# A change to a kernel

A Trainium2 kernel in raw Bass. Each change is traced through the code before it is run; then its result is given, and at the end why.

## The inputs

From the reference program:

~~~python
kernel_name = 'mk_gnn_resnorm_d4_gnn_r32_20a787'
~~~

The reference program's inputs, by name, type and shape:

~~~text
x: float32 [6250, 64]
src: int32 [100000]
dst: int32 [100000]
edge_attr_32: float32 [100000, 32]
edge_type_2: int32 [100000]
L0_gnn_relation_emb: float32 [2, 64]
L0_gnn_att_w: float32 [128, 1]
L0_gnn_att_b: float32 [1]
L0_gnn_W_w: float32 [64, 64]
L0_gnn_W_b: float32 [64]
L1_gnn_W_std: float32 [64, 64]
L1_gnn_a_src_std: float32 [64]
L1_gnn_a_dst_std: float32 [64]
L1_gnn_b_std: float32 [64]
L1_gnn_W_skip: float32 [128, 64]
L1_gnn_a_src_skip: float32 [64]
L1_gnn_a_dst_skip: float32 [64]
L1_gnn_b_skip: float32 [64]
L2_gnn_Wq: float32 [64, 64]
L2_gnn_bq: float32 [64]
L2_gnn_Wk: float32 [64, 64]
L2_gnn_bk: float32 [64]
L2_gnn_Wf: float32 [64, 64]
L2_gnn_bf: float32 [64]
L3_gnn_Wq: float32 [3, 64, 64]
L3_gnn_Wk: float32 [3, 64, 64]
L3_gnn_Wv: float32 [3, 64, 64]
L3_gnn_Wo: float32 [3, 64, 64]
L3_gnn_We: float32 [3, 32, 4]
L3_gnn_Wem: float32 [3, 160, 32]
L3_gnn_bem: float32 [3, 32]
L3_gnn_gn: float32 [3, 64]
L3_gnn_bn: float32 [3, 64]
L3_gnn_ge: float32 [3, 32]
L3_gnn_be: float32 [3, 32]
~~~

## The kernel

This version passes the check below. Parts that the changes do not touch are left out, as marked.

~~~python
from contextlib import ExitStack, contextmanager
import math
import numpy as np
import concourse.bass as bass
from concourse import mybir
F32 = mybir.dt.float32
I32 = mybir.dt.int32
BF16 = mybir.dt.bfloat16
ALU = mybir.AluOpType
ACT = mybir.ActivationFunctionType
AX = mybir.AxisListType
P = 128
N, E, D, DE, NH = 6250, 100000, 64, 32, 4
C = -(-N // P)
NP = P * C
K = 28
CHUNKS = 28
KT = K * CHUNKS
EP = P * KT
LOOPS = CHUNKS // 2
BIG = 1.0e30
REP = 4
# ... lines 23 to 44 left out
def words(shapes):
    return sum(math.prod(shape[1:]) for shape in shapes.values())
# ... lines 47 to 70 left out
    def signals(self, names, pairs="", prefix=""):
# ... lines 72 to 74 left out
    def sbuf(self, name, shape, dtype=F32):
        return self.ctx.enter_context(scratch(self.nc, name, shape, dtype))
# ... lines 77 to 84 left out
def phase(nc):
    with ExitStack() as ctx:
# ... lines 87 to 89 left out
        with nc.Block(no_gpsimd_drain=True) as block:
            @block.gpsimd
            def _(gp):
# ... lines 93 to 104 left out
    return bass.IndirectOffsetOnAxis(ap=ap, axis=0)
def bc(ap, n):
    return ap.unsqueeze(len(ap.shape)).to_broadcast([*ap.shape, n])
def mid(ap, n):
    return ap.unsqueeze(1).to_broadcast([ap.shape[0], n, ap.shape[1]])
def flat(ap):
    return ap.rearrange("p a b -> p (a b)")
# ... lines 112 to 114 left out
def start_tiles():
# ... lines 116 to 118 left out
    return (work, later), (halves, dict(pairs=[P, 2, K, P]))
def start(nc, g, a):
    with phase(nc) as ph:
        tables, hots = start_tiles()
        work, later = ph.shared("work", *tables)
# ... lines 124 to 129 stand in the diff
        layer0_edges(nc, g, a, ph, banks, later, ready)
def prepare(nc, g, a, ph, banks, tiles, halves, b_rows):
    s = ph.signals("dst_loaded loaded hist_done dve_link pool_link pe_done zeros_set zeroed b_zeroed acc_zeroed ready "
                   "first_rows firsts_ready keys_set keys_turned keys_stored", "onehot_ready onehot_used", prefix="start_")
    dst_i, lo_i, src_i, typ_i, kpos = (tiles[n].bitcast(I32) for n in "dst_i lo_i src_i typ_i kpos".split())
    dst_f, lo_f, hi_f, work = (tiles[n] for n in "dst_f lo_f hi_f work".split())
    lo_i, src_i, typ_i, kpos = (x[:, 0:KT] for x in (lo_i, src_i, typ_i, kpos))
    lo_f, hi_f, work = (x[:, 0:KT] for x in (lo_f, hi_f, work))
# ... lines 138 to 144 left out
    hi_b = ph.sbuf("hi_b", [P, KT], BF16)
    zero_hot = ph.sbuf("zero_hot", [P, P], BF16)
    zeros = ph.sbuf("zeros", [P, 1568])
    empty = ph.sbuf("empty", [1, 72])
    count = ph.sbuf("count", [P, C])
# ... lines 150 to 164 stand in the diff
    def _(sp):
        sp.dma_start(dst_i, a["dst_ext"]).then_inc(s["dst_loaded"], 16)
        sp.dma_start(src_i, a["src_pad"]).then_inc(s["loaded"], 16)
        sp.dma_start(typ_i, a["type_pad"]).then_inc(s["loaded"], 16)
        sp.dma_start(g.x[:], node_rows(a["x_pad"])).then_inc(s["loaded"], 16)
        sp.dma_start(gat_wT[:], a["gat_wT"]).then_inc(s["loaded"], 16)
        sp.dma_start(gat_a[:], a["gat_a"]).then_inc(s["loaded"], 16)
        sp.dma_start(g.gat_w[:, 0, 0:D], a["gat_w_skip"]).then_inc(s["loaded"], 16)
# ... lines 173 to 181 stand in the diff
        act.dma_start(g.d_b64[0:EP, :].rearrange("(p k) w -> p (k w)", p=P).rearrange("p (r x) -> p r x", x=1568),
                      mid(zeros[:], KT * D // 1568)).then_inc(s["b_zeroed"], 16)
        for r in range(REP):
            act.dma_start(g.d_acc[r][0:2 * NP, :].rearrange("(p k) w -> p (k w)", p=P)
                          .rearrange("p (r x) -> p r x", x=1568),
                          mid(zeros[:], 2 * C * D // 1568)).then_inc(s["acc_zeroed"], 16)
            act.dma_start(g.d_acc[r][2 * NP:, :], zeros[:, 0:D]).then_inc(s["acc_zeroed"], 16)
        act.dma_start(g.d_b1[0:EP, :].rearrange("(p k) w -> p (k w)", p=P), zeros[:, 0:KT]).then_inc(s["zeroed"], 16)
        n = 1
        for d in (g.d_b1, g.d_b64, g.d_b96):
            act.dma_start(d[EP:EP + 2 * K, :], zeros[0:2 * K, 0:d.shape[1]]).then_inc(s["zeroed"], 16)
            n += 1
        for d in (g.d_e66, g.d_e72):
            w = d.shape[1]
            act.dma_start(d[EP + 1:, :], zeros[:, 0:w]).then_inc(s["zeroed"], 16)
# ... lines 197 to 199 left out
        act.wait_ge(s["acc_zeroed"], 16 * 2 * REP)
        act.wait_ge(s["zeroed"], 16 * n)
    @block.gpsimd
    def _(gp):
        gp.iota(iota_i[:], [[1, P]], base=0, channel_multiplier=0).then_inc(s["pool_link"], 1)
        gp.iota(pcol_i[:], [[0, 1]], base=0, channel_multiplier=1).then_inc(s["pool_link"], 1)
        gp.iota(ncol_i[:], [[P, C]], base=0, channel_multiplier=1).then_inc(s["pool_link"], 1)
        gp.iota(row_i[:], [[1, C]], base=0, channel_multiplier=C).then_inc(s["pool_link"], 1)
        gp.iota(kpos, [[1, KT]], base=0, channel_multiplier=KT).then_inc(s["pool_link"], 1)
        gp.wait_ge(s["dst_loaded"], 16)
        for k in range(K):
            gp.indirect_dma_start(b_rows[:, 0, k, :], None, g.d_x[:, :],
                                  offset(dst_i[:, 1 + k:2 + k])).then_inc(s["first_rows"], 16)
        gp.wait_ge(s["first_rows"], 16 * K)
    @block.vector
    def _(v):
        link = Link(v, s["dve_link"])
# ... lines 217 to 231 left out
        with v.Fori(0, LOOPS) as t:
            for b in range(2):
                cols = bass.ds((2 * t + b) * K, K)
                v.wait_ge(s["onehot_used"][b], t + 1)
                nc.vector.tensor_tensor(lo_hot[:, b], iota_w[:], mid(lo_b[:, cols], P), ALU.is_equal)
                nc.vector.tensor_tensor(hi_hot[:, b], iota_w[:, 0:C, :], mid(hi_b[:, cols], C),
                                        ALU.is_equal).then_inc(s["onehot_ready"][b], 1)
# ... lines 239 to 249 left out
        nc.vector.tensor_copy(sums[:, 0], count[:]).then_inc(s["ready"], 1)
# ... lines 251 to 267 left out
        def table_row(out, ids, lo, lo_f, hi_f):
            link(nc.vector.tensor_scalar(lo, ids, P - 1, None, ALU.bitwise_and))
            link(nc.vector.tensor_tensor(hi_f, ids, lo, ALU.subtract))
            link(nc.vector.tensor_scalar(lo_f, lo, float(C), None, ALU.mult))
            link(nc.vector.scalar_tensor_tensor(out, hi_f, 1.0 / P, lo_f, ALU.mult, ALU.add))
# ... lines 273 to 291 stand in the diff
        link(nc.vector.tensor_scalar(g.cut[:], g.same[:, 0:KT], -1.0, BIG, ALU.add, ALU.mult))
        link(nc.vector.tensor_tensor(work[:], dst_f[:, 2:KT + 2], dst_f[:, 1:KT + 1], ALU.is_equal))
# ... lines 294 to 303 left out
        nc.vector.tensor_scalar(bnd[:, 5:6], bnd[:, 4:5], -1.0, BIG, ALU.add, ALU.mult).then_inc(s["ready"], 1)
# ... lines 305 to 309 left out
    def _(pe):
# ... lines 311 to 314 left out
        with pe.Fori(0, LOOPS) as t:
            for b in range(2):
                pe.wait_ge(s["onehot_ready"][b], t + 1)
                for k in range(K):
                    mm = nc.tensor.matmul(ps_hist[:, 0:C], lo_hot[:, b, :, k], hi_hot[:, b, :, k],
                                          start=False, stop=False)
                mm.then_inc(s["onehot_used"][b], 1)
        nc.tensor.matmul(ps_hist[:, 0:C], zero_hot[:], zero_hot[:, 0:C],
                         start=False, stop=True).then_inc(s["hist_done"], 1)
# ... lines 324 to 331 stand in the diff
                         start=True, stop=True)
        nc.tensor.matmul(ps_w[:, 0:2], gat_wT[:, 0:2 * D], gat_a[:, 0:2], start=True, stop=True)
# ... lines 334 to 336 left out
def layer0_edges(nc, g, a, ph, banks, tiles, ready):
    BANK = 8
    SG = [(k, min(k + BANK, K)) for k in range(0, K, BANK)]
    KG = [(k, k + 4) for k in range(0, K, 4)]
# ... lines 341 to 345 left out
    b_rows, pairs, earlier, sums = (tiles[n] for n in "b_rows pairs earlier sums".split())
    b_f = ph.sbuf("b_f", [P, 2, D, K])
# ... lines 348 to 354 left out
    prod = ph.sbuf("prod", [P, C, D])
    rel_prod = ph.sbuf("rel_prod", [P, D])
    rel = ph.sbuf("rel", [P, 2])
    dot = ph.sbuf("dot", [P, C])
# ... lines 359 to 365 left out
    def _(sp):
# ... lines 367 to 369 left out
        with sp.Fori(0, LOOPS) as t:
            for b in range(2):
                cols = bass.ds((2 * t + b) * K, K)
# ... lines 373 to 375 left out
    def _(v):
# ... lines 377 to 380 left out
        pre = Link(v, s["spread_link"], 1)
# ... lines 382 to 394 left out
        with v.Fori(0, LOOPS) as t:
            for b in range(2):
                chunk = 2 * t + b
                link = Link(v, s["dve_link"], chunk * LINKS)
                cols = bass.ds(chunk * K, K)
# ... lines 400 to 412 left out
                for f0, f1 in SPREAD:
                    part = flat(b_f[:, b, f0:f1, :])
# ... lines 415 to 434 left out
    def _(pe):
        for b in range(2):
            pe.sem_inc(s["pairs_used"][b], 1)
        with pe.Fori(0, LOOPS) as t:
            for b in range(2):
                chunk = 2 * t + b
                pe.wait_ge(s["keys_f"], chunk + 1)
                for i, (k0, k1) in enumerate(KG):
                    if i >= 2:
                        pe.wait_ge(s["pairs_ready"], len(KG) * chunk + i - 1)
                    for k in range(k0, k1):
                        mm = nc.tensor.matmul(ps_key[i % 2][:, (k - k0) * P:(k - k0 + 1) * P],
# ... lines 447 to 452 left out
                for i, (k0, k1) in enumerate(SG):
                    for k in range(k0, k1):
                        mm = nc.tensor.matmul(ps_sum[:, i, (k - k0) * D:(k - k0 + 1) * D],
# ... lines 456 to 458 left out
    def _(act):
# ... lines 460 to 482 left out
    def _(gp):
        for b in range(2):
            for r in range(REP):
                gp.dma_start(prime[0:1, REP * b + r:REP * b + r + 1], g.d_x[0:1, 0:1]).then_inc(added[b][r], 16)
        gp.wait_ge(ready["b_zeroed"], 16)
        gp.wait_ge(ready["firsts_ready"], 1)
        gp.wait_ge(ready["loaded"], 16 * 7)
# ... lines 490 to 492 left out
        gp.wait_ge(ready["acc_zeroed"], 16 * 2 * REP)
        with gp.Fori(0, LOOPS) as t:
            for b in range(2):
# ... lines 496 to 498 left out
                for k in range(K):
                    r = k % REP
                    if k >= REP:
                        gp.wait_ge(added[b][r], 16 * (PER * t + k // REP + 1))
# ... lines 503 to 507 left out
        for r in range(REP):
            for b in range(2):
                gp.wait_ge(added[b][r], 16 * (PER * LOOPS + 1))
        gp.wait_ge(s["x_spread"], 16 * C)
# ... lines 512 to 537 stand in the diff
    return nc.vector.tensor_copy(out[:, width:width + heads], maxima)
def edges(nc, g, ph, banks, rows, tiles, ready, kind, a=None, update=False, clear=None):
    H = NH if kind == "multi" else 1
    FZ = D + H
    R = FZ + H
    table = {"gat": g.d_t66, "dot": g.d_t128, "multi": g.d_t160 if update else g.d_t128}[kind]
    TW = table.shape[1]
# ... lines 545 to 547 left out
    BW = spread.shape[1]
    seed0 = D + 1 if kind == "gat" else 0
    states = g.d_e72 if kind == "multi" else g.d_e66
    multi = kind == "multi"
    EW = DE if multi else 1
    G4 = K // 4
    HALVES = ((0, 4), (4, G4))
    turns = 2 if update else 1
    MR = min(BW, MASK_ROWS)
    PARTS = BW // MR
    PW = MR
    HF = D // H
    if multi:
        FR = HF // 2
        SCANS = [(h * HF + f, h * HF + f + FR, h * FR) for h in range(H) for f in range(0, HF, FR)]
    else:
        FR = FZ // 2 + 1
# ... lines 565 to 572 stand in the diff
                   "states_half tails_wide tails_turned join_link tails_shifted tails_exp tails_joined tails_given "
# ... lines 574 to 581 stand in the diff
    logits = ph.sbuf("logits", [P, H, K])
    factors = ph.sbuf("factors", [P, 2, H, K])
    first_f = ph.sbuf("first_f", [P, H])
# ... lines 585 to 603 stand in the diff
    keep = flat(ps_keep)[:, 0:(H * FR if multi else FR) * K].rearrange("p (f k) -> p f k", k=K)
    ps_t, ps_b = banks[:, 3, 0:2 * P], banks[:, 3, 2 * P:2 * P + 2 * FZ]
    norm = ps_em.rearrange("p a x -> p (a x)")[:, 0:K * DE].rearrange("p (k f) -> p k f", f=DE)
    def e_columns(b, q):
        return e_rows[:, b, 4 * q:4 * q + 4, :].rearrange("p k f -> p (k f)")
    block = ph.now
    def pairs(eng, body):
        with eng.Fori(0, LOOPS - 1 if X else LOOPS) as t:
            for b in range(2):
                body(t, b, True)
        if X:
# ... lines 615 to 621 stand in the diff
            sp.dma_start(w_e[:], a["w_e"]).then_inc(s["loaded"], 16)
            if update:
                sp.dma_start(w_em[:], a["w_em"]).then_inc(s["loaded"], 16)
                sp.dma_start(gs[:], a["e_norm"].partition_broadcast(P)).then_inc(s["loaded"], 16)
        for n in range(1, AHEAD + 4 if X else 1):
            if n > 2:
                sp.wait_ge(s["hot_made"], X * (n - 2))
            sp.dma_start(keys[:, n % 2], step_keys(n)).then_inc(s["keys_loaded"][n % 2], 16)
        if clear is not None:
            sp.wait_ge(s["zeros_set"], 1)
        sp.wait_ge(ready["spread_done"], 16 * C)
        for c in range(2):
            if c:
                sp.wait_ge(s["b_turned"], c)
            sp.dma_start(b_rows[:], edge_rows(spread)[:, c * K:c * K + K, :]).then_inc(s["b_loaded"], 16)
        def one(t, b, more):
            chunk = 2 * t + b
            cols = bass.ds(chunk * K, K)
            if multi:
                if update:
                    sp.wait_ge(s["e_stored"][b], 16 * (t + 1))
                sp.sem_inc(s["sp_steps"], 1)
                sp.dma_start(e_rows[:, b], edge_rows(g.d_edge)[:, cols, :]).then_inc(s["e_loaded"][b], 16)
            sp.wait_ge(s["b_turned"], chunk + 2)
            sp.dma_start(b_rows[:], edge_rows_after(spread, 2 * K)[:, cols, :]).then_inc(s["b_loaded"], 16)
            if X and more:
                sp.sem_inc(s["sp_steps"], 1)
                sp.wait_ge(s["hot_made"], X * (chunk + AHEAD + 2))
                sp.dma_start(keys[:, b], step_keys(chunk + AHEAD + 4)).then_inc(s["keys_loaded"][b], 16)
            if clear is not None:
                sp.dma_start(edge_rows(clear)[:, cols, :], zeros[:]).then_inc(s["e_stored"][b], 16)
            if kind == "dot":
                sp.dma_start(edge_rows(g.d_edge)[:, cols, :],
                             edge_rows(a["edge_pad"])[:, cols, :]).then_inc(s["e_stored"][b], 16)
# ... lines 656 to 663 left out
    def _(gp):
# ... lines 665 to 682 left out
    def _(act):
# ... lines 684 to 704 left out
        def one(t, b, more):
            chunk = 2 * t + b
            cols = bass.ds(chunk * K, K)
            if not update:
                act.wait_ge(s["spread_done"], (PARTS + 1) * (chunk + 1))
                widen_mask((chunk + 1) * K)
            if multi and not update:
                turn_e(chunk)
            if update:
                act.wait_ge(s["pre_ready"], chunk + 1)
                nc.scalar.activation(norm, norm, ACT.Gelu_apprx_tanh).then_inc(s["gelu_done"], 1)
                act.wait_ge(s["centred"], chunk + 1)
                nc.scalar.activation(sq[:], norm, ACT.Square).then_inc(s["squared"], 1)
                act.wait_ge(s["var_ready"], chunk + 1)
                nc.scalar.activation(stat[:, 1], stat[:, 1], ACT.Sqrt).then_inc(s["rooted"], 1)
                turn_e(2 * chunk + 1)
                act.wait_ge(s["e_ready"][b], t + 1)
                act.dma_start(edge_rows(g.d_edge)[:, cols, :], e_rows[:, b]).then_inc(s["e_stored"][b], 16)
            if update:
                act.wait_ge(s["spread_done"], (PARTS + 1) * (chunk + 2))
                widen_mask((chunk + 2) * K)
            act.wait_ge(s["logits_done"], chunk + 1)
            nc.scalar.activation(weights, factors[:, 1], ACT.Exp)
            if multi:
                nc.scalar.activation(keep_z[:, :, 1:], factors[:, 0, :, 1:], ACT.Exp)
            nc.scalar.activation(first_f[:], factors[:, 0, :, 0], ACT.Exp).then_inc(s["exps_done"], 1)
            for h in range(H):
                wide = nc.scalar.activation(keep[:, h * FR:(h + 1) * FR, 1:], mid(factors[:, 0, h, 1:], FR), ACT.Exp)
            wide.then_inc(s["factors_wide"], 1)
            if update:
                turn_e(2 * chunk + 2)
            act.wait_ge(s["spread_done"], (PARTS + 1) * (chunk + 1) + 1)
            turn_b(chunk + 2, b)
            act.wait_ge(s["stored"][b], 16 * (t + 1))
            act.wait_ge(s["states_half"], chunk + 1)
            nc.scalar.copy(state[:, b, :, 0:FA], values[:, b, 0:FA, :].rearrange("p f k -> p k f"))
            act.wait_ge(s["states_done"], chunk + 1)
            nc.scalar.copy(state[:, b, :, FA:], values[:, b, FA:, :].rearrange("p f k -> p k f")).then_inc(s["states_turned"], 1)
            act.wait_ge(s["states_turned"], chunk + 3)
            act.dma_start(edge_rows(states)[:, cols, :], state[:, b]).then_inc(s["stored"][b], 16)
        pairs(act, one)
        act.wait_ge(s["tails_shifted"], 1)
        nc.scalar.activation(flat(fac[:]), flat(fac[:]), ACT.Exp).then_inc(s["tails_exp"], 1)
        for b in range(2):
            act.wait_ge(s["stored"][b], 16 * (LOOPS + 1))
            if update:
# ... lines 751 to 769 stand in the diff
                for b in range(2):
                    columns(2 * t + b + AHEAD + 3, 1 - b)
        def join_tails():
            pe.wait_ge(s["tails_wide"], 1)
            nc.tensor.transpose(ps_t[0:FZ, 0:P], g.tail[:, 0:FZ], g.ident[:])
            nc.tensor.transpose(ps_t[0:FZ, P:2 * P], wide[:], g.ident[:]).then_inc(s["tails_turned"], 1)
            pe.wait_ge(s["tails_joined"], 1)
            nc.tensor.transpose(ps_b[:, 0:FZ], sm[:, 0:P], g.ident[0:FZ, 0:FZ])
            nc.tensor.transpose(ps_b[:, FZ:2 * FZ], mx[:, 0:P], g.ident[0:FZ, 0:FZ]).then_inc(s["tails_given"], 1)
# ... lines 779 to 781 left out
        pe.wait_ge(s["loaded"], 16 * (3 if update else 1))
        def turn(n, b):
            for half, (q0, q1) in enumerate(HALVES):
                if half:
                    pe.wait_ge(s["e_copied"], 2 * n + 1)
                for q in range(q0, q1):
                    mm = nc.tensor.transpose(ps_eT[:, (q - q0) * P:(q - q0 + 1) * P],
                                             e_columns(b, q), g.ident[:])
                mm.then_inc(s["e_turned"], 1)
        def old_product(chunk, b, round_, again=True):
            pe.wait_ge(s["e_loaded"][b], 16 * (round_ + 1))
            turn(2 * chunk, b)
            if again:
                pe.wait_ge(s["pre_ready"], chunk)
            for q in range(G4):
                if q % 4 == 0:
                    pe.wait_ge(s["e_copied"], 4 * chunk + q // 4 + 1)
                mm = nc.tensor.matmul(ps_em[:, q // 4, (q % 4) * P:(q % 4 + 1) * P], e_T[:, q, :],
                                      w_em[:], start=True, stop=True)
# ... lines 801 to 836 stand in the diff
                                        bc(member[:, i], TW), ALU.mult).then_inc(s["cols_taken"], 1)
            v.wait_ge(s["cols_taken"], X * n)
            link(nc.vector.tensor_reduce(out, found.rearrange("p x c w -> p x w c"), AX.X, ALU.add))
        for b in range(2):
            nc.vector.tensor_copy(idx[:, b], g.src[:, b * K:b * K + K]).then_inc(s["idx_ready"][b], 1)
# ... lines 842 to 856 stand in the diff
            nc.vector.memset(zeros[:], 0.0).then_inc(s["zeros_set"], 1)
        nc.vector.memset(maxima[:], -BIG)
        nc.vector.memset(values[:, 1], 0.0)
        nc.vector.memset(keep[:, :, 0:1], 0.0)
        if multi:
# ... lines 862 to 865 left out
        v.sem_inc(s["we_read"], 1)
# ... lines 867 to 869 left out
        def spread_part(chunk, b, start, i, before):
# ... lines 871 to 877 left out
            part = flat(b_f[:, b, i * PW:(i + 1) * PW, :])
            mask = ps_same[:, 0:PW * K]
            nc.vector.tensor_tensor_scan(part, mask, part, 0.0, ALU.mult, ALU.add).then_inc(s["spread_done"], 1)
        for i in range(PARTS):
# ... lines 882 to 888 stand in the diff
            G, B, V = rows[:, b], b_f[:, b].rearrange("p f k -> p k f"), values[:, b]
            cut_c = g.cut[:, bass.ds(chunk * K, K)]
            def spread_next(i):
                spread_part(chunk + 1, 1 - b, (chunk + 1) * K, i, b_f[:, b, :, K - 1])
            v.wait_ge(s["spread_done"], (PARTS + 1) * (chunk + 1))
            v.wait_ge(s["gathered"][b], 16 * (KG * (t + 1) - (X * AHEAD if b == 0 else 0)))
            nc.vector.tensor_copy(idx[:, b], g.src[:, bass.ds((chunk + 2) * K, K)]).then_inc(s["idx_ready"][b], 1)
            if update:
# ... lines 897 to 902 left out
                v.wait_ge(s["e_product"], chunk + 1)
                nc.vector.tensor_tensor(norm, pre[:], norm, ALU.add).then_inc(s["pre_ready"], 1)
# ... lines 905 to 913 left out
                nc.vector.tensor_scalar(stat[:, 1], stat[:, 1], 1.0 / DE, 1e-5, ALU.mult, ALU.add).then_inc(s["var_ready"], 1)
# ... lines 915 to 919 left out
                nc.vector.tensor_tensor(e, norm, mid(gs[:, 1], K), ALU.add).then_inc(s["e_ready"][b], 1)
# ... lines 921 to 947 left out
            nc.vector.tensor_tensor(factors[:, 0], factors[:, 0], maxima[:, :, 1:], ALU.subtract).then_inc(s["logits_done"], 1)
# ... lines 949 to 961 left out
            before = values[:, 1 - b, 0:FZ, K - 1]
# ... lines 963 to 972 left out
            for f0, f1, m in SCANS:
                last = nc.vector.tensor_tensor_scan(flat(V[:, f0:f1, :]), flat(keep[:, m:m + f1 - f0, :]),
                                                    flat(V[:, f0:f1, :]), 0.0, ALU.mult, ALU.add)
                if f1 == FA:
                    last.then_inc(s["states_half"], 1)
            last.then_inc(s["states_done"], 1)
            v.wait_ge(s["states_done"], chunk + 1)
# ... lines 980 to 986 stand in the diff
        nc.vector.memset(sm[:, 0:1], 0.0)
        nc.vector.tensor_copy(g.tail[:, 0:R], values[:, 1, :, K - 1])
        widen_maxima(nc, wide, values[:, 1, FZ:R, K - 1], D, H).then_inc(s["tails_wide"], 1)
        link = Link(v, s["join_link"])
# ... lines 991 to 996 left out
        nc.vector.tensor_tensor(fac[:, 0], fac[:, 0], mx[:, 1:], ALU.subtract).then_inc(s["tails_shifted"], 1)
        v.wait_ge(s["tails_exp"], 1)
        link(nc.vector.tensor_tensor(fac[:, 1], fac[:, 1], ps_t[0:FZ, 0:P], ALU.mult))
        nc.vector.tensor_tensor_scan(sm[:, 1:], fac[:, 0], fac[:, 1], sm[:, 0:1], ALU.mult, ALU.add).then_inc(s["tails_joined"], 1)
        v.wait_ge(s["tails_given"], 1)
        link(nc.vector.tensor_copy(g.given[:, 0:2 * FZ], ps_b))
PART_BUFS = 4
TURNS = ((0, 4), (4, GC))
assert C == NG * GC and GC <= 8
# ... lines 1006 to 1012 stand in the diff
    turned = dict(agg_T=[D + 1 if summing else D, 2 if w_o is not None else 1, GC, P],
                  rows_T=[width + (1 if extra else 0), 2, GC, P])
    return turned, tiles
def nodes(nc, g, ph, banks, turned, tiles, kind, rows=None, bias=None, gelu=False, renew=False, w_o=None, h_norm=None, copy=None,
# ... lines 1017 to 1019 left out
    H = NH if kind == "multi" else 1
    FZ = D + H
    R = FZ + H
    states = g.d_e72 if kind == "multi" else g.d_e66
    gat, multi, summing = kind == "gat", kind == "multi", kind == "sum"
# ... lines 1025 to 1037 left out
    place = {o: i for i, o in enumerate(order)}
    per = 512 // out_w if out_w else GC
    pieces = [(k, min(k + per, GC)) for k in range(0, GC, per)]
    NB = len(pieces)
    kin = width + (1 if extra else 0)
    groups = GROUPS
    loads = [x for x in (w_o, h_norm, bias, None if from_sbuf else weights) if x is not None]
# ... lines 1045 to 1049 left out
    agg, part, st, own, tmp = (tiles[n] for n in "agg part st own tmp".split())
# ... lines 1051 to 1053 left out
    both = ph.sbuf("both", [P, FZ])
    merged = ph.sbuf("merged", [P, R])
    bias_sb = ph.sbuf("bias", [P, D])
    gs = ph.sbuf("gs", [P, 2, D])
# ... lines 1058 to 1065 left out
    ps_turn, ps_mix, ps_out = (banks[:, 1], banks[:, 2]), banks[:, 3], banks[:, 4:4 + NB]
# ... lines 1067 to 1069 left out
    def _(sp):
# ... lines 1071 to 1085 left out
        for j, (c0, c1) in enumerate(groups if store is not None else ()):
# ... lines 1087 to 1090 left out
        for j, (c0, c1) in enumerate(groups if out_w else ()):
# ... lines 1092 to 1101 left out
    def _(v):
        link = Link(v, s["dve_link"])
# ... lines 1104 to 1123 left out
        def finish(j):
            cols = slice(*groups[j])
# ... lines 1126 to 1163 left out
        def normalise(j, n=0):
            cols = slice(*groups[j])
# ... lines 1166 to 1207 left out
    def _(act):
# ... lines 1209 to 1211 left out
        def functions(j):
            cols = slice(*groups[j])
# ... lines 1214 to 1222 left out
        def copy_turned(step, j):
            _, turned_T, w = turned_rows(step, j)
# ... lines 1225 to 1252 left out
    def _(pe):
# ... lines 1254 to 1257 left out
        for p, (step, j) in enumerate(order):
            src, src_T, w = turned_rows(step, j)
            ready = "summed" if step == "mix" else "normed" if norm else "gelu_done"
            pe.wait_ge(s[ready], j + 1)
            for i, (k0, k1) in enumerate(TURNS):
                if p:
                    pe.wait_ge(s["turn_copied"], 2 * p - 1 + i)
                for k in range(k0, k1):
                    mm = nc.tensor.transpose(ps_turn[i][0:w, (k - k0) * P:(k - k0 + 1) * P],
# ... lines 1267 to 1269 left out
            if step == "mix":
# ... lines 1271 to 1274 left out
                for k in range(GC):
                    mm = nc.tensor.matmul(ps_mix[:, k * D:(k + 1) * D], agg_T[:, j % 2, k, :], w_o_sb[:],
                                          start=True, stop=True)
                mm.then_inc(s["mixed"], 1)
            else:
                for n, (k0, k1) in enumerate(pieces):
                    if j:
                        pe.wait_ge(s["result_copied"], NB * (j - 1) + n + 1)
                    for k in range(k0, k1):
                        mm = nc.tensor.matmul(ps_out[:, n, (k - k0) * out_w:(k - k0 + 1) * out_w],
                                              rows_T[:, j % 2, k, :], weights if from_sbuf else w_sb[:],
                                              start=True, stop=True)
                    mm.then_inc(s["multiplied"], 1)
    @block.gpsimd
    def _(gp):
# ... lines 1290 to 1297 left out
        for j, (c0, c1) in enumerate(groups if not summing else ()):
# ... lines 1299 to 1301 left out
        if out_w:
            d, f0, f1 = spread
            for j, (c0, c1) in enumerate(groups):
                gp.wait_ge(s["result_copied"], NB * (j + 1))
                for c in range(c0, c1):
                    gp.indirect_dma_start(d[:, :], offset(g.idx_first[:, c:c + 1]),
                                          out[:, c, f0:f1], None).then_inc(s["spread_done"], 16)
# ... lines 1309 to 1315 stand in the diff
        wide, chunk = ph.shared("wide", *[f for _, f in (node_tiles(**node), edge_tiles(**edge) if edge else ({}, {}))])
        banks = ph.psum("banks", [P, 8, 512])[:]
        ph.now = ph.block()
        ready = nodes(nc, g, ph, banks, turned, wide, **node)
# ... lines 1320 to 1323 left out
def build(nc, a, out):
    g = Graph()
    with ExitStack() as ctx:
        def sb(name, shape, dt=F32):
            return ctx.enter_context(nc.sbuf_tensor(name, shape, dt))
        def dram(name, shape, dt=F32):
# ... lines 1330 to 1342 stand in the diff
        g.idx_first, g.idx_last = sb("idx_first", [P, C], I32), sb("idx_last", [P, C], I32)
        g.seed, g.tail = sb("seed", [P, 96]), sb("tail", [P, 72])
        g.given = sb("given", [P, 2 * 68])
        g.gat_w = sb("gat_w", [P, 2, D + 2])
        g.d_x = a["x_pad"]
        g.d_acc = [dram(f"d_acc{r}", [ACC_ROWS, D]) for r in range(REP)]
        g.d_b1, g.d_b64, g.d_b96 = (dram(f"d_b{w}", [B_ROWS, w]) for w in (1, 64, 96))
        g.d_e66, g.d_e72 = (dram(f"d_e{w}", [E_ROWS, w]) for w in (66, 72))
# ... lines 1351 to 1357 stand in the diff
        with scratch(nc, "proj", [P, C, D + 2]) as proj:
            g.proj = proj
            gat = dict(out=proj, out_w=D + 2, from_sbuf=True, tables=[(g.d_t66, 0, D + 2)],
# ... lines 1361 to 1368 left out
            layer(nc, g, dict(kind="gat", rows=g.x, bias=a["b_skip"], renew=True, weights=a["l2_w"], extra=True,
                              out_w=3 * D, tables=[(g.d_t128, 0, 2 * D), (g.d_q64, 2 * D, 3 * D)],
                              spread=(g.d_b64, 2 * D, 3 * D), seed=(g.d_q64, D)), dict(kind="dot", a=a))
        layer(nc, g, dict(kind="dot", rows=g.x, copy=g.h, weights=a["l3_w0"], extra=True, out_w=192,
                          tables=[(g.d_t128, 0, 128), (g.d_q64, 128, 192)], spread=(g.d_b64, 128, 192),
                          seed=(g.d_q64, D)), dict(kind="multi", a=w_edges(0)))
# ... lines 1375 to 1379 left out
        layer(nc, g, dict(kind="multi", w_o=a["w_o"][2], h_norm=a["h_norm"][2], store=out))
_OUT = ((N, D), "float32")
def lay_out(x, src, dst, edge_attr_32, edge_type_2, L0_gnn_relation_emb, L0_gnn_att_w, L0_gnn_att_b, L0_gnn_W_w,
# ... lines 1383 to 1390 left out
    ids = np.full(EP + 2, NP - 1, np.int32)
    ids[0] = -1
    ids[1:E + 1] = dst
    f = np.float32
    L = L3_gnn_Wq.shape[0]
# ... lines 1396 to 1398 left out
    w_e = np.zeros((L, P, 16), f)
# ... lines 1400 to 1442 left out
~~~

## The check

Each version is built for the chip and then run in the instruction-level simulator with its race detector on. The run must end, and the outputs must be finite and agree with the reference within bounds. A version can fail by a data race, a semaphore race, a deadlock, NaN or inf, wrong values, a read of memory that it has not written, or a refusal by the build. The simulator fills memory that was never written with NaN and refuses most reads of bytes that still belong to an earlier tile. The race detector takes semaphore waits and drains, with what follows from them, as order. Queue order serves between TensorE's matmuls and transposes, except in the row-tile case below; on another engine it does not order a compute instruction's write after an earlier compute instruction's read, whatever the distance. It also counts as data races, when nothing orders them, two engines on one PSUM bank and 32-partition quadrant, reads included; two matmuls from different row tiles of one tiling mode into one bank and quadrant; and two Pool instructions in which different Q7 cores both read or both write the same 16 partitions, the cores being counted from each operand's start partition. A wait on an engine's compute instruction covers its earlier compute instructions. Most reads of SBUF or PSUM bytes last written under another tensor's name are refused, padding included.

## Change 1, to the kernel above

~~~diff
--- before.py
+++ after.py
@@ -124,6 +124,8 @@
         halves, pairs = ph.shared("hots", *hots)
         later.update(pairs)
         later["b_rows"] = ph.sbuf("b_rows", [P, 2, K, D])[:]
+        g.key = ph.sbuf("key", [P, KT])
+        g.before, g.after = ph.sbuf("before", [P, P]), ph.sbuf("after", [P, P])
         banks = ph.psum("banks", [P, 8, 512])[:]
         ph.now = ph.block(drained=False)
         ready = prepare(nc, g, a, ph, banks, work, halves, later["b_rows"])
@@ -150,15 +152,16 @@
     nonempty = ph.sbuf("nonempty", [P, C])
     sums = ph.sbuf("sums", [P, 4, C])
     bnd = ph.sbuf("bnd", [P, 8])
-    set_i = ph.sbuf("set_i", [P, STEPS, PICKED], I32)
-    set_f = ph.sbuf("set_f", [P, STEPS, PICKED])
-    picked = ph.sbuf("picked", [P, 2, STEPS, PICKED])
-    set_row = ph.sbuf("set_row", [P, STEPS + 1, PICKED])
-    turned_keys = ph.sbuf("turned_keys", [(STEPS + 1) * PICKED, P])
+    widest, longest = max(k for k, _ in PICKS.values()), max(n for _, n in PICKS.values())
+    set_i = ph.sbuf("set_i", [P, longest, widest], I32)
+    set_f = ph.sbuf("set_f", [P, longest, widest])
+    picked = ph.sbuf("picked", [P, 2, longest, widest])
+    set_row = {n: ph.sbuf(f"set_row{n}", [P, steps + 1, k]) for n, (k, steps) in PICKS.items()}
+    turned_keys = {n: ph.sbuf(f"turned_keys{n}", [(steps + 1) * k, P]) for n, (k, steps) in PICKS.items()}
     gat_wT = ph.sbuf("gat_wT", [D, D + 2 * D])
     gat_a = ph.sbuf("gat_a", [D, 4])
     ps_hist, ps_cum, ps_tot, ps_w = (banks[:, i] for i in range(2, 6))
-    ps_turn = ps_cum[0:(STEPS + 1) * PICKED, 128:256]
+    ps_turn = {n: ps_cum[0:(steps + 1) * k, (i + 1) * P:(i + 2) * P] for i, (n, (k, steps)) in enumerate(PICKS.items())}
     block = ph.now
     LOADS = 7
     @block.sync
@@ -173,9 +176,10 @@
         sp.dma_start(g.gat_w[0:D, 1, 0:D], a["gat_w_std"]).then_inc(s["loaded"], 16)
         sp.wait_ge(s["dst_loaded"], 16)
         sp.wait_ge(s["loaded"], 16 * LOADS)
-        sp.wait_ge(s["keys_set"], 2)
-        sp.dma_start(g.d_key.rearrange("(r p) -> r p", p=P), turned_keys[:]).then_inc(s["keys_stored"], 16)
-        sp.wait_ge(s["keys_stored"], 16)
+        for i, n in enumerate(PICKS):
+            sp.wait_ge(s["keys_set"], len(PICKS) + i + 1)
+            sp.dma_start(g.d_key[n].rearrange("(r p) -> r p", p=P), turned_keys[n][:]).then_inc(s["keys_stored"], 16)
+        sp.wait_ge(s["keys_stored"], 16 * len(PICKS))
     @block.scalar
     def _(act):
         act.wait_ge(s["zeros_set"], 1)
@@ -273,19 +277,29 @@
         v.wait_ge(s["loaded"], 16 * LOADS)
         table_row(g.src[:, 0:KT], src_i[:], lo_i[:], lo_f[:], hi_f[:])
         link(nc.vector.memset(g.src[:, KT:], 0))
-        link(nc.vector.memset(set_row[:, STEPS:, :], 0.0))
-        for part, ids in enumerate((hi_f, lo_f)):
-            nc.vector.tensor_copy(picked[:, part, 0:AHEAD, :], ids[:, K - PICKED * (AHEAD + 1):K - PICKED].rearrange(
-                "p (c k) -> p c k", k=PICKED))
-            link(nc.vector.tensor_copy(picked[:, part, AHEAD:, :], ids.rearrange("p (c k) -> p c k", k=K)[:, :, K - PICKED:]))
-        link(nc.vector.tensor_scalar(set_i[:], picked[:, 0], 37.0 / P, None, ALU.mult))
-        link(nc.vector.tensor_scalar(set_i[:], set_i[:], 8, None, ALU.logical_shift_right))
-        link(nc.vector.tensor_scalar(set_f[:], set_i[:], float(SET), None, ALU.mult))
-        link(nc.vector.scalar_tensor_tensor(g.in_set[:], picked[:, 0], 1.0 / P, set_f[:], ALU.mult, ALU.subtract))
-        nc.vector.tensor_tensor(set_row[:, 0:STEPS, :], set_f[:], picked[:, 1], ALU.add).then_inc(s["keys_set"], 1)
-        v.wait_ge(s["keys_set"], 1)
-        v.wait_ge(s["keys_turned"], 1)
-        nc.vector.tensor_copy(turned_keys[:], ps_turn).then_inc(s["keys_set"], 1)
+        for n, (cols, steps) in PICKS.items():
+            ahead = steps - CHUNKS
+            high, low, whole, part = (x[:, 0:steps, 0:cols] for x in (picked[:, 0], picked[:, 1], set_i, set_f))
+            link(nc.vector.memset(set_row[n][:, steps:, :], 0.0))
+            for one, ids in ((high, hi_f), (low, lo_f)):
+                if ahead:
+                    nc.vector.tensor_copy(one[:, 0:ahead], ids[:, K - cols * (ahead + 1):K - cols].rearrange(
+                        "p (c k) -> p c k", k=cols))
+                link(nc.vector.tensor_copy(one[:, ahead:], ids.rearrange("p (c k) -> p c k", k=K)[:, :, K - cols:]))
+            if n == 7:
+                link(nc.vector.tensor_scalar(whole, high, 37.0 / P, None, ALU.mult))
+                link(nc.vector.tensor_scalar(whole, whole, 8, None, ALU.logical_shift_right))
+                link(nc.vector.tensor_scalar(part, whole, float(n), None, ALU.mult))
+            else:
+                link(nc.vector.tensor_scalar(whole, high, 1.0 / P, None, ALU.mult))
+                link(nc.vector.tensor_scalar(whole, whole, 64 - n, None, ALU.bitwise_and))
+                link(nc.vector.tensor_copy(part, whole))
+            link(nc.vector.scalar_tensor_tensor(g.in_set[n][:], high, 1.0 / P, part, ALU.mult, ALU.subtract))
+            nc.vector.tensor_tensor(set_row[n][:, 0:steps, :], part, low, ALU.add).then_inc(s["keys_set"], 1)
+            v.wait_ge(s["keys_set"], list(PICKS).index(n) + 1)
+        for i, n in enumerate(PICKS):
+            v.wait_ge(s["keys_turned"], i + 1)
+            nc.vector.tensor_copy(turned_keys[n][:], ps_turn[n]).then_inc(s["keys_set"], 1)
         table_row(g.dst0[:], dst_i[:, 1:2], lo_i[:, 0:1], lo_f[:, 0:1], hi_f[:, 0:1])
         link(nc.vector.scalar_tensor_tensor(g.key[:], typ_i[:], float(NP), g.src[:, 0:KT], ALU.mult, ALU.add))
         link(nc.vector.tensor_copy(g.row[:], row_i[:]))
@@ -324,8 +338,9 @@
         pe.wait_ge(s["ready"], 1)
         nc.tensor.matmul(ps_cum[:, 0:C], g.before[:], sums[:, 0], start=True, stop=True)
         nc.tensor.matmul(ps_tot[:, 0:C], g.ones[:], sums[:, 0], start=True, stop=True).then_inc(s["pe_done"], 1)
-        pe.wait_ge(s["keys_set"], 1)
-        nc.tensor.transpose(ps_turn, flat(set_row[:]), g.ident[:]).then_inc(s["keys_turned"], 1)
+        for i, n in enumerate(PICKS):
+            pe.wait_ge(s["keys_set"], i + 1)
+            nc.tensor.transpose(ps_turn[n], flat(set_row[n][:]), g.ident[:]).then_inc(s["keys_turned"], 1)
         pe.wait_ge(s["loaded"], 16 * LOADS)
         pe.wait_ge(s["ready"], 2)
         nc.tensor.matmul(ps_tot[0:68, 128:256], bnd[:, 5:6].to_broadcast([P, 68]), g.ident[:],
@@ -512,26 +527,36 @@
 NG = 7
 GC = C // NG
 GROUPS = [(j * GC, (j + 1) * GC) for j in range(NG)]
-COLS = {"gat": 4}
-PICKED = max(COLS.values())
-AHEAD = 2
-STEPS = AHEAD + CHUNKS
-SETS = 7
-SET = C // SETS
-assert SETS * SET == C
+COLS = {"gat": 4, "dot": 2, "multi": 2}
+SET_OF = {"gat": 7, "dot": 4, "multi": 4}
+AHEAD_OF = {"gat": 2, "dot": 0, "multi": 0}
+HOT_BUFS = {"gat": 2, "dot": 1, "multi": 1}
+PICKS = {SET_OF[kind]: (COLS[kind], AHEAD_OF[kind] + CHUNKS) for kind in COLS}
 def edge_tiles(kind, update=False, clear=None, **_):
-    X = COLS.get(kind, 0)
+    X, SET = 0 if update else COLS[kind], SET_OF[kind]
+    SETS = -(-C // SET)
     H = NH if kind == "multi" else 1
     R = D + 2 * H
     TW = {"gat": D + 2, "dot": 2 * D, "multi": 2 * D + DE if update else 2 * D}[kind]
     BW = {"gat": 1, "dot": D, "multi": D + DE if update else D}[kind]
     EW = DE if kind == "multi" else 1
-    tiles = dict(b_rows=[P, K, BW], b_f=[P, 2, BW, K], values=[P, 2, R, K], state=[P, 2, K, R],
-                 prod=[P, K, D if kind != "gat" else 1], e_rows=[P, 2, K, EW],
-                 e_T=[P, K // 4 if kind == "multi" else 1, P], pre=[P, K, EW], sq=[P, K, EW],
-                 zeros=[P, K if clear is not None else 1, 96])
+    R2 = [P, 2, R, K], [P, 2, K, R]
+    b_f, prod, e_T = [P, 2, BW, K], [P, K, D if kind != "gat" else 1], [P, K // 4 if kind == "multi" else 1, P]
+    tiles = dict(values=R2[0], b_f=b_f) if kind == "dot" else dict(values=R2[0], prod=prod, e_T=e_T)
+    if X and kind != "gat":
+        kept = node_tiles("gat", out_w=3 * D)[1]
+        table = kept.pop("out")
+        tiles.update(before_table=[P, words(kept) - words(tiles)], kept_table=table)
+    else:
+        tiles.update(b_rows=[P, K, BW])
+    tiles.update({"b_f": b_f} if kind != "dot" else {"e_T": e_T})
+    tiles.update(state=R2[1], e_rows=[P, 2, K, EW],
+                 pre=[P, K, EW if update else 1], sq=[P, K, EW if update else 1],
+                 zeros=[P, K, 96] if clear is not None else [P, 1, 1])
     if X:
-        tiles.update(hot=[P, 2, X, SETS, P], keys=[P, 2, X, P], found=[P, X, SET, TW])
+        tiles.update(hot=[P, HOT_BUFS[kind], X, SETS, P], found=[P, X, SET, TW if kind == "gat" else 1])
+        if kind != "dot":
+            tiles["keys"] = [P, 2, X, P]
     return dict(rows=[P, 2, K, TW]), tiles
 def widen_maxima(nc, out, maxima, width, heads):
     nc.vector.tensor_copy(out[:, 0:width].rearrange("p (h d) -> p h d", h=heads), bc(maxima, width // heads))
@@ -565,8 +590,9 @@
         SCANS = [(0, FR, 0), (FR, FZ, 0)]
     FA = SCANS[len(SCANS) // 2 - 1][1]
     LINES = [(k, k + K // 4) for k in range(0, K, K // 4)]
-    X = COLS.get(kind, 0)
-    KG = K - X
+    X, SET = 0 if update else COLS[kind], SET_OF[kind]
+    SETS = -(-C // SET)
+    KG, AHEAD, HOTS = K - X, AHEAD_OF[kind], HOT_BUFS[kind]
     s = ph.signals("pool_steps sp_steps we_read state_init dve_link logits_done exps_done loaded e_turned e_copied "
                    "e_product we_product pre_ready gelu_done centred squared var_ready rooted tail_saved "
                    "b_loaded b_turned spread_done mask_ready factors_wide states_done states_turned zeros_set "
@@ -574,8 +600,11 @@
                    "hot_made cols_done cols_taken first_copied first_link",
                    "idx_ready e_loaded gathered rows_used stored e_ready e_stored keys_loaded", "edge_")
     rows = rows["rows"]
-    b_rows, b_f, values, state, prod, e_rows, e_T, pre, sq, zeros = (
-        tiles[n] for n in "b_rows b_f values state prod e_rows e_T pre sq zeros".split())
+    b_f, values, state, e_rows, e_T, pre, sq, zeros = (
+        tiles[n] for n in "b_f values state e_rows e_T pre sq zeros".split())
+    free = flat(g.proj[:]) if kind == "dot" else None
+    prod = tiles["prod"] if kind != "dot" else free[:, 0:K * D].rearrange("p (k f) -> p k f", f=D)
+    b_rows = tiles["b_rows"] if "b_rows" in tiles else tiles["kept_table"][:, 0:K, TW:TW + BW]
     idx = ph.sbuf("idx", [P, 2, K], I32)
     given = ph.sbuf("given", [P, FZ])
     maxima = ph.sbuf("maxima", [P, H, K + 1])
@@ -585,19 +614,24 @@
     stat = ph.sbuf("stat", [P, 2, K])
     w_em = ph.sbuf("w_em", [P, P if update else 1])
     w_e = ph.sbuf("w_e", [P, 16])
-    gs = ph.sbuf("gs", [P, 2, DE])
+    gs = ph.sbuf("gs", [P, 2, DE if update else 1])
     prime = ph.sbuf("prime", [1, 4])
     wide = ph.sbuf("tail_maxima", [P, FZ])
-    mx, sm = ph.sbuf("mx", [FZ, P + 1]), ph.sbuf("sm", [FZ, P + 1])
-    fac = ph.sbuf("fac", [FZ, 2, P])
+    ends = ph.sbuf("ends", [FZ, 4 * P + 2])[:] if kind == "gat" else flat(prod)[0:FZ, 0:4 * P + 2]
+    mx, sm, fac = ends[:, 0:P + 1], ends[:, P + 1:2 * P + 2], ends[:, 2 * P + 2:].rearrange("p (a x) -> p a x", a=2)
     if X:
         member = ph.sbuf("member", [P, X, SET])
-        hot, keys, found = tiles["hot"], tiles["keys"], tiles["found"]
-        first_rows = g.row.rearrange("p (s c) -> p s c", c=SET)[:, :, 0]
-        ps_first = banks[:, 0, 0:SETS]
+        hot = tiles["hot"]
+        keys = tiles["keys"] if kind != "dot" else free[:, K * D:K * D + 2 * X * P].rearrange(
+            "p (b x e) -> p b x e", b=2, x=X)
+        found = tiles["found"] if kind == "gat" else flat(prod)[:, 0:X * SET * TW].rearrange("p (x c w) -> p x c w", c=SET, w=TW)
+        table_sb = g.proj if kind == "gat" else ready["out"]
+        in_set = g.in_set[SET]
+        first_rows = g.row[:, 0:C:SET]
+        ps_first = banks[:, 5, 480:480 + SETS] if multi else banks[:, 0, 0:SETS]
         ps_cols = [banks[:, 1 + i, 0:SET * TW] for i in range(X)]
     ps_eT, ps_em, ps_we, ps_same, ps_w, ps_keep = (
-        banks[:, 0], banks[:, 1:3], banks[:, 3], banks[:, 5, 256:] if X else banks[:, 4], banks[:, 5], banks[:, 6:8])
+        banks[:, 0], banks[:, 1:3], banks[:, 3], banks[:, 5, 256:] if kind == "gat" else banks[:, 4], banks[:, 5], banks[:, 6:8])
     same_w = ps_same[:, 0:MR * K].rearrange("p (f k) -> p f k", k=K)
     weights = ps_w[:, 0:H * K].rearrange("p (h k) -> p h k", k=K)
     keep_z = ps_w[:, H * K:2 * H * K].rearrange("p (h k) -> p h k", k=K)
@@ -615,7 +649,7 @@
             for b in range(2):
                 body(LOOPS - 1, b, False)
     def step_keys(n):
-        return g.d_key[bass.ds((n - 1) * X * P, X * P)].partition_broadcast(P)
+        return g.d_key[SET][bass.ds((n - 1) * X * P, X * P)].partition_broadcast(P)
     @block.sync
     def _(sp):
         if multi:
@@ -751,19 +785,21 @@
                 act.wait_ge(s["e_stored"][b], 16 * (LOOPS + 1))
     @block.tensor
     def _(pe):
+        sets = [0, SETS - 1, *range(1, SETS - 1)]
         def columns(n, place, first=False):
             for i in range(X):
                 if not first:
                     pe.wait_ge(s["cols_taken"], X * (n - 2) + i + 1)
                 pe.wait_ge(s["hot_made"], X * (n - 1) + i + 1)
-                for j in range(SETS):
-                    mm = nc.tensor.matmul(ps_cols[i], hot[:, place, i, j, :],
-                                          flat(g.proj[:, j * SET:(j + 1) * SET, :]),
-                                          start=j == 0, stop=j == SETS - 1)
+                for j in sets:
+                    c0, c1 = j * SET, min(j * SET + SET, C)
+                    mm = nc.tensor.matmul(ps_cols[i][:, 0:(c1 - c0) * TW], hot[:, place % HOTS, i, j, :],
+                                          table_sb[:, c0:c1, 0:TW], start=j == 0, stop=j == sets[-1])
                 mm.then_inc(s["cols_done"], 1)
         if X:
             pe.wait_ge(ready["result_copied"], ready["copied"])
             columns(1, 1, True)
+        if X and not multi:
             for n in range(2, AHEAD + 3):
                 columns(n, n % 2)
             with pe.Fori(0, LOOPS - 1) as t:
@@ -801,36 +837,38 @@
             mm.then_inc(s["e_product"], 1)
         if update:
             old_product(0, 0, 0, False)
-        with pe.Fori(0, LOOPS) as t:
-            for b in range(2):
-                chunk = 2 * t + b
-                if update:
-                    pe.wait_ge(s["e_product"], chunk + 1)
-                    pe.wait_ge(s["e_ready"][b], t + 1)
-                    turn(2 * chunk + 1, b)
-                else:
-                    pe.wait_ge(s["e_loaded"][b], 16 * (t + 1))
-                    turn(chunk, b)
-                pe.wait_ge(s["we_read"], chunk + 1)
-                for q in range(G4):
-                    if q % 4 == 0:
-                        pe.wait_ge(s["e_copied"], 2 * (turns * chunk + turns - 1) + q // 4 + 1)
-                    mm = nc.tensor.matmul(ps_we[:, q * 16:(q + 1) * 16], e_T[:, q, :], w_e[:],
-                                          start=True, stop=True)
-                mm.then_inc(s["we_product"], 1)
-                if update:
-                    old_product(chunk + 1, 1 - b, t + b)
+        def one(t, b, more):
+            chunk = 2 * t + b
+            if update:
+                pe.wait_ge(s["e_product"], chunk + 1)
+                pe.wait_ge(s["e_ready"][b], t + 1)
+                turn(2 * chunk + 1, b)
+            else:
+                pe.wait_ge(s["e_loaded"][b], 16 * (t + 1))
+                turn(chunk, b)
+            pe.wait_ge(s["we_read"], chunk + 1)
+            for q in range(G4):
+                if q % 4 == 0:
+                    pe.wait_ge(s["e_copied"], 2 * (turns * chunk + turns - 1) + q // 4 + 1)
+                mm = nc.tensor.matmul(ps_we[:, q * 16:(q + 1) * 16], e_T[:, q, :], w_e[:],
+                                      start=True, stop=True)
+            mm.then_inc(s["we_product"], 1)
+            if update:
+                old_product(chunk + 1, 1 - b, t + b)
+            if X and (more or b == 0):
+                columns(chunk + 2, b)
+        pairs(pe, one)
         join_tails()
     LINKS = {"gat": 6, "dot": 7, "multi": 13 if update else 6}[kind] + (2 if X else 0)
     @block.vector
     def _(v):
-        def one_hots(place, loads):
-            v.wait_ge(s["keys_loaded"][place], 16 * loads)
+        def one_hots(n, key, loads):
+            v.wait_ge(s["keys_loaded"][key], 16 * loads)
             for i in range(X):
-                nc.vector.tensor_tensor(hot[:, place, i], mid(keys[:, place, i, :], SETS), bc(ps_first, P),
+                nc.vector.tensor_tensor(hot[:, n % HOTS, i], mid(keys[:, key, i, :], SETS), bc(ps_first, P),
                                         ALU.is_equal).then_inc(s["hot_made"], 1)
         def pick(n, out, link):
-            link(nc.vector.tensor_tensor(member[:], mid(g.iota[:, 0:SET], X), bc(g.in_set[:, n - 1, :], SET), ALU.is_equal))
+            link(nc.vector.tensor_tensor(member[:], mid(g.iota[:, 0:SET], X), bc(in_set[:, n - 1, :], SET), ALU.is_equal))
             for i in range(X):
                 v.wait_ge(s["cols_done"], X * (n - 1) + i + 1)
                 nc.vector.tensor_tensor(found[:, i], ps_cols[i].rearrange("p (c w) -> p c w", w=TW),
@@ -842,15 +880,15 @@
         for b in range(2):
             v.sem_inc(s["rows_used"][b], 1)
         if X:
+            v.wait_ge(ready["result_copied"], ready["copied"])
             nc.vector.tensor_copy(ps_first, first_rows).then_inc(s["first_copied"], 1)
             v.wait_ge(s["first_copied"], 1)
-            v.wait_ge(ready["result_copied"], ready["copied"])
-            one_hots(1, 1)
-            one_hots(0, 1)
+            for n in range(1, HOTS + 1):
+                one_hots(n, n % 2, 1)
             link = Link(v, s["first_link"])
             for n in range(AHEAD):
                 pick(n + 1, rows[:, 0, KG - X * (AHEAD - n):K - X * (AHEAD - n), :], link)
-                one_hots((n + 3) % 2, (n + 4) // 2)
+                one_hots(n + 3, (n + 3) % 2, (n + 4) // 2)
         v.wait_ge(ready["spread_done"], 16 * C)
         v.wait_ge(ready["seeded"], 16)
         if clear is not None:
@@ -882,7 +920,8 @@
             spread_part(0, 0, 0, i, g.seed[:, seed0:seed0 + BW])
         if X:
             pick(AHEAD + 1, rows[:, 0, KG:K, :], link)
-            one_hots((AHEAD + 3) % 2, (AHEAD + 4) // 2)
+            n = AHEAD + 1 + HOTS
+            one_hots(n, n % 2, (n + 1) // 2)
         def one(t, b, more):
             chunk = 2 * t + b
             link = Link(v, s["dve_link"], chunk * LINKS)
@@ -980,7 +1019,8 @@
             if X and (more or b == 0):
                 pick(chunk + AHEAD + 2, rows[:, 1 - b, KG:K, :], link)
             if X and more:
-                one_hots(b, t + 3 + b)
+                n = b + AHEAD + 2 + HOTS
+                one_hots(n, n % 2, t + (n + 1) // 2)
             assert link.n == LINKS or not more, (kind, update, link.n)
         pairs(v, one)
         nc.vector.memset(mx[:, 0:1], -BIG)
@@ -1006,7 +1046,7 @@
 def node_tiles(kind, width=D, extra=False, w_o=None, out_w=0, out=None, **_):
     R = D + 2 * (NH if kind == "multi" else 1)
     summing = kind == "sum"
-    tiles = dict(agg=[P, C, D], part=[P, PART_BUFS if summing else 1, 2, REP, GC * D if summing else 1],
+    tiles = dict(agg=[P, C, D], part=[P, PART_BUFS if summing else 1, 2, REP, GC * D if summing else 8],
                  st=[P, C, 1 if summing else R], own=[P, GC, D], tmp=[P, GC, D])
     if out is None and out_w:
         tiles["out"] = [P, C, out_w]
@@ -1309,7 +1349,7 @@
             gp.wait_ge(s["tabled"], 16 * len(tables) * NG)
             gp.indirect_dma_start(g.seed[:, 0:seed[1]], None, seed[0][:, :],
                                   offset(g.dst0[:])).then_inc(s["seeded"], 16)
-    return dict(s, copied=NB * NG)
+    return dict(s, copied=NB * NG, out=out)
 def layer(nc, g, node, edge=None):
     with phase(nc) as ph:
         turned, rows = ph.shared("turned", *[f for f, _ in (node_tiles(**node), edge_tiles(**edge) if edge else ({}, {}))])
@@ -1330,13 +1370,11 @@
             return nc.dram_tensor(name, shape, dt, kind="Internal").ap()
         g.x, g.h = sb("x", [P, C, D]), sb("h", [P, C, D])
         g.ident, g.ones, g.iota = sb("ident", [P, P]), sb("ones", [P, P]), sb("iota", [P, P])
-        g.before, g.after = sb("before", [P, P]), sb("after", [P, P])
         g.pcol = sb("pcol", [P, 1])
         g.row = sb("row", [P, C])
         g.same, g.cut = sb("same", [P, KT + 2 * K]), sb("cut", [P, KT])
         g.src = sb("src", [P, KT + 2 * K], I32)
-        g.key = sb("key", [P, KT])
-        g.in_set = sb("in_set", [P, STEPS, PICKED])
+        g.in_set = {n: sb(f"in_set{n}", [P, steps, k]) for n, (k, steps) in PICKS.items()}
         g.attention = sb("attention", [P, 2, C])
         g.pass_cut = sb("pass_cut", [68, P])
         g.dst0, g.idx_join = sb("dst0", [P, 1], I32), sb("idx_join", [P, 1], I32)
@@ -1351,7 +1389,7 @@
         g.d_t66, g.d_t128, g.d_t160 = (dram(f"d_t{w}", [NP, w]) for w in (66, 128, 160))
         g.d_q64, g.d_q96 = dram("d_q64", [NP, 64]), dram("d_q96", [NP, 96])
         g.d_edge = dram("d_edge", [EP, DE])
-        g.d_key = dram("d_key", [(STEPS + 1) * PICKED * P])
+        g.d_key = {n: dram(f"d_key{n}", [(steps + 1) * k * P]) for n, (k, steps) in PICKS.items()}
         start(nc, g, a)
         def w_edges(i):
             return {k: a[k][i] for k in ("w_e", "w_em", "e_norm")}
~~~

### Trace

**Step 1. Hunks in order.**
- start(): key, before and after become phase tensors.
- prepare tiles: set_row, turned_keys and ps_turn become dicts over PICKS.
- prepare SP: one key store per entry, on keys_set and keys_stored.
- prepare vector: a loop makes the key rows of both sets, then a loop copies both turned blocks.
- prepare PE: one transpose per entry, on keys_set and keys_turned.
- Constants and edge_tiles: "dot" and, without update, "multi" get X=2, with SET=4, SETS=13. New tiles are before_table and kept_table.
- edges(): prod, keys, found and b_rows become views for some kinds. The ends view holds mx, sm and fac. ps_first moves to bank 5 for multi.
- PE columns(): set order, table operand and hot slot change. Vector one_hots gets a separate n and key slot.
- node_tiles: last dim of part goes from 1 to 8. nodes() also returns out. build(): in_set and d_key become dicts.

**Step 2. Constants.** C = 49, KT = 784, LOOPS = 14. PICKS = {7: (4, 30), 4: (2, 28)}, and the repeated key 4 gets the same value. Set 7 gives a set_row of 31*4 = 124 columns, and set 4 gives 29*2 = 58. The PSUM views are ps_turn[7] = ps_cum[0:124, 128:256] and ps_turn[4] = ps_cum[0:58, 256:384]. Both stay within 512 columns. ps_cum is `banks[:, 3]`, so both blocks lie in bank 3, and their partitions overlap in quadrants 0 and 1.

**Step 3. Key arithmetic for set 4.** Is masking right? hi_f/128 is an integer 0..48, and `64 - n` = 60 clears its low two bits, which gives the set start. in_set is then 0..3. The row key is part + 49*lo, and `g.row[:, 0:C:SET]` gives 49p + 0, 4, ..., 48, which is 13 sets. The values match. For set 7 the multiply by 37 and shift by 8 are unchanged.

**Step 4. keys_set counts.** The vector engine raises it to 1 (set 7) and 2 (set 4), then to 3 and 4 with the two copies. PE waits for 1 and 2. SP waits for `len(PICKS) + i + 1` = 3 and 4. All increments come from one engine, and every wait can be met. No deadlock arises here.

**Step 5. Ordering of the two transposes against the copies.** PE runs:
`pe.wait_ge(s["keys_set"], i + 1)`, then the transpose into ps_turn[n] with `.then_inc(s["keys_turned"], 1)`.
The vector engine, after both key rows, runs:
`v.wait_ge(s["keys_turned"], i + 1)`, then `tensor_copy(turned_keys[n][:], ps_turn[n])`.

By hand: keys_set = 1 releases transpose 7, and keys_turned becomes 1 while the vector engine builds set 4. The set 4 tensor_tensor completes and keys_set = 2. That single event releases two parties. PE passes its wait for 2 and writes ps_turn[4] in bank 3, partitions 0..57. The vector engine passes `wait_ge(keys_set, 2)`, then `wait_ge(keys_turned, 1)`, which is already met, and reads ps_turn[7] in bank 3, partitions 0..123.

Does anything order transpose 4 against the first copy? The copy's wait is for 1, so it covers only transpose 7. Transpose 4 waits for keys_set 2, which comes before the copy. The copy itself raises keys_set to 3, for which PE does not wait. The vector engine waits for keys_turned 2 only before its second copy. The two accesses are unordered.

The Trainium skill, on PSUM, says that a TensorE write and a VectorE read on one bank and quadrant at once is a collision even at disjoint columns. The different column ranges 128:256 and 256:384 therefore do not save it. The old code had one transpose, and its single copy waited for it, so this overlap is new.

**Step 6. What follows on PE.** After the transposes, PE waits for loaded and ready = 2, then writes ps_tot in bank 4. That adds no order backwards between transpose 4 and the first copy. The finding of step 5 stands.

**Step 7. Could the build refuse first?** Matmul widths are 7*66 = 462 for gat and 4*128 = 512 for the others, each at most one bank. The last set has 1*128 columns. For dot, proj has 49*66 = 3234 words and the views use 1792 + 512 = 2304. `found` needs 2*4*128 = 1024 of prod's 1792 words. The ends view needs 514. LINKS adds 2, matching the two links of pick. The SBUF total cannot be formed, because many allocations are left out.

**Step 8. Does kept_table line up?** The gat node list without out is agg 3136, part 64, st 3234, own 448, tmp 448, in all 7330 words. For dot the tiles in front are values 3696 + b_f 3584 = 7280, so before_table is 50 words. For multi they are 4032 + 1792 + 896 = 6720, leaving 610. Both are positive, and the table starts at word 7330 either way.

**Step 9. b_rows in kept_table.** It takes columns 128:192 of table rows 0..27. The spread DMAs read them and SP waits `ready["spread_done"], 16 * C`. The q64 table store reads them too. Whether SP waits for `tabled` lies in left-out lines, so this stays open and is not counted.

**Step 10. One-hot slots with HOTS = 1.** Does one_hots(2) overwrite hot while PE reads step 1? pick(1) waits for cols_done X*0 + i + 1 up to 2 before one_hots(2) is issued, so the reads are finished. For dot the PE steps run 1, 2, then 3..28, since 2*12 + 1 + 3 = 28. For multi, columns(chunk + 2) ends at chunk 26, step 28. The last step_keys is 25 + 4 = 29, and the 58 rows hold 29 steps. The counts close.

**Step 11. ps_first in bank 5 for multi.** ScalarE writes weights and keep_z there between logits_done and exps_done, and one_hots comes at the end of the vector body. The vector engine's wait for exps_done is in left-out lines, so no fault is claimed.

**Step 12. Weighing.** Step 5 is visible in full in printed lines. It sits in the first phase, and no semaphore path orders the pair. The later doubts rest on unseen lines and come afterwards. The forecast is a data race: PE's transpose of set 4 against the vector engine's copy of set 7's block, in PSUM bank 3, quadrants 0 and 1.

Verdict before the run: it fails with a data race (chance of passing: 4 in 100).

### Result

The version failed with a data race.

~~~text
PsumBankConflict: PSUM bank conflict (core 0): DVE READ(banks_55) and the earlier PE WRITE(banks_55) both use PSUM bank 3, partitions 0-31, and nothing orders them: the earlier instruction is PE instruction #790 and engine DVE is only synchronized with PE instructions through #789.
Prior Instruction I-499 :  PE Matmult wait:S[start_keys_set]>=2 out=[dt.float32@banks_55_set+1792:[[4096, 58], [1, 128]]] in=[dt.float32@ident_set:[[128, 128], [1, 128]], dt.float32@set_row4_75_set:[[58, 128], [1, 58]]] start_tensor_calc=True stop_tensor_calc=True is_transpose=True tile_size=(128, 64) tile_position=(0, 0)  update:S[start_keys_turned]++1
Current Instruction I-372 : DVE TensorCopy wait:S[start_keys_turned]>=1 out=[dt.float32@turned_keys7_76_set:[[128, 124], [1, 128]]] in=[dt.float32@banks_55_set+1664:[[4096, 124], [1, 128]]]  update:S[start_keys_set]++1
~~~

## Trying a fix

Step 5 found this fault. The message matches it: I-372, the DVE copy into turned_keys7, waits only for keys_turned 1 (PE #789), while PE #790, I-499, writes ps_turn[4] in bank 3. A repair must hold the first copy until both transposes finish.

~~~diff
--- before.py
+++ after.py
@@ -299,5 +299,5 @@
             v.wait_ge(s["keys_set"], list(PICKS).index(n) + 1)
         for i, n in enumerate(PICKS):
-            v.wait_ge(s["keys_turned"], i + 1)
+            v.wait_ge(s["keys_turned"], len(PICKS))
             nc.vector.tensor_copy(turned_keys[n][:], ps_turn[n]).then_inc(s["keys_set"], 1)
         table_row(g.dst0[:], dst_i[:, 1:2], lo_i[:, 0:1], lo_f[:, 0:1], hi_f[:, 0:1])
~~~

Both copies now wait for keys_turned 2, so no PE write to bank 3 is left beside them. PE needs only keys_set 1 and 2, raised before either copy, and SP still gets 3 and 4, so no deadlock is added and no space is used. The main risk is a second fault in the layers behind: b_rows in kept_table against the table stores, or the SBUF total. The printed counts close, which favours a pass. Chance of passing: 77 in 100.

The patched version passed the check.

The pass confirms that waiting for `keys_turned` 2 cures the fault; the patched version was not run on a chip. The patch gives up only copying set 7's block ahead of the second transpose. "A repair must hold the first copy until both transposes finish" is too strong: PE's second wait could ask for `keys_set` 3, which the first copy raises. The change's other hunks passed together, so none is proven alone.

## Why change 1 failed

The rule is in the message and in the Trainium skill's PSUM page: two engines conflict by bank and quadrant, even at disjoint columns. In the kernel before the change, one transpose and one copy that waited for it left no second PE write here.

That page measures a TensorE write against a VectorE read as an error (1004) with wrong data read, so a chip would be harmed when the two overlap in time (not run).

The trace in hindsight. The forecast was right. Step 5 decided it, and step 2 supplied the shared bank and the overlapping partitions, 0..57 against 0..123.

The recount agrees with the trace: 124 and 58 columns, 7330 words before the table, gaps of 50 and 610, and for set 4 a last one-hot step of 28 and a last key step of 29.

Steps 9 and 11 rested on left-out lines and said so. The patched version's pass, with the same lines there, shows that the checker finds no fault in either; it settles nothing about the chip.

To carry over. When one PSUM transpose and its copy become several in one bank, check that each later TensorE write is ordered against the VectorE read of that bank and quadrant, before it or after it. The write's wait for its own input does not give that order where the input is made before that read, and separate columns do not help.
